# A change to a kernel

A Trainium2 kernel in raw Bass. Each change is traced through the code before it is run; then its result is given, and at the end why.

## The inputs

From the reference program:

~~~python
kernel_name = 'mk_prb_d1_jaxref_r4_38bd3c'
_drawn_inputs = setup_inputs
def setup_inputs(seed: int=0):
    np.random.seed(seed)
    _w = jnp.asarray
    def _L0_attn_setup():
        import jax, jax.numpy as jnp
        import numpy as np
        K_FACTOR = 0.5
        key = jax.random.key(seed)
        k1, k2, k3, k4 = jax.random.split(key, 4)
        B, S, H, I = (1, 512, 1024, 2752)
        x = jax.random.normal(k1, (B, S, H), dtype=jnp.float32)
        w_gate = jax.random.normal(k2, (I, H), dtype=jnp.float32) * 0.02
        w_up = jax.random.normal(k3, (I, H), dtype=jnp.float32) * 0.02
        w_down = jax.random.normal(k4, (H, I), dtype=jnp.float32) * 0.02
        return {'x': x, 'w_gate': w_gate, 'w_up': w_up, 'w_down': w_down}
    _L0_attn_in = _L0_attn_setup()
    def _L0_ffn_setup():
        import jax, jax.numpy as jnp
        import numpy as np
        HID, INT, LAT, NE, K = (1024, 2048, 512, 8, 2)
        LN_EPS = 1e-05
        def _layernorm(x, gamma, beta):
            mu = jnp.mean(x, axis=-1, keepdims=True)
            var = jnp.var(x, axis=-1, keepdims=True)
            return (x - mu) * jax.lax.rsqrt(var + LN_EPS) * gamma + beta
        key = jax.random.key(seed)
        ks = jax.random.split(key, 8)
        s = lambda d: 1.0 / np.sqrt(d)
        return {'hidden_states': jax.random.normal(ks[0], (4, 512, HID), jnp.float32), 'gate_w': jax.random.normal(ks[1], (HID, NE), jnp.float32) * s(HID), 'up_w': jax.random.normal(ks[2], (HID, INT), jnp.float32) * s(HID), 'down_w': jax.random.normal(ks[3], (INT, HID), jnp.float32) * s(INT), 'fc1_w': jax.random.normal(ks[4], (HID, LAT), jnp.float32) * s(HID), 'fc2_w': jax.random.normal(ks[5], (LAT, HID), jnp.float32) * s(LAT), 'expert_w': jax.random.normal(ks[6], (LAT, LAT), jnp.float32), 'ln_gamma': jnp.ones((HID,), jnp.float32), 'ln_beta': jnp.zeros((HID,), jnp.float32)}
    _L0_ffn_in = _L0_ffn_setup()
    _d = {'L0_attn_x': _L0_attn_in['x'], 'L0_attn_w_gate': _L0_attn_in['w_gate'], 'L0_attn_w_up': _L0_attn_in['w_up'], 'L0_attn_w_down': _L0_attn_in['w_down'], 'L0_ffn_gate_w': _L0_ffn_in['gate_w'], 'L0_ffn_up_w': _L0_ffn_in['up_w'], 'L0_ffn_down_w': _L0_ffn_in['down_w'], 'L0_ffn_fc1_w': _L0_ffn_in['fc1_w'], 'L0_ffn_fc2_w': _L0_ffn_in['fc2_w'], 'L0_ffn_expert_w': _L0_ffn_in['expert_w'], 'L0_ffn_ln_gamma': _L0_ffn_in['ln_gamma'], 'L0_ffn_ln_beta': _L0_ffn_in['ln_beta']}
    _x0 = _d['L0_attn_x']
    _d['L0_attn_x'] = jax.random.normal(jax.random.fold_in(jax.random.key(seed), 1), (4, 512, 1024), dtype=_x0.dtype)
    del _x0
    return _d
def setup_inputs(seed=0):
    import zlib
    import numpy as np
    out = dict(_drawn_inputs(seed))
    spreads = {'L0_ffn_ln_gamma': (1.0, 0.2), 'L0_ffn_ln_beta': (0.0, 0.1)}
    factors = {}
    for name, (base, spread) in spreads.items():
        noise = np.random.default_rng([zlib.crc32(name.encode()), seed]).standard_normal(out[name].shape)
        drawn = base * np.exp(spread * noise) if base else spread * noise
        out[name] = jnp.asarray(drawn.astype(out[name].dtype))
    for name, factor in factors.items():
        out[name] = (out[name] * factor).astype(out[name].dtype)
    return out
~~~

## The kernel

This version passes the check below. Parts that the changes do not touch are left out, as marked.

~~~python
from collections import namedtuple
from contextlib import ExitStack
import numpy as np
import concourse.bass as bass
from concourse import mybir
F32 = mybir.dt.float32
F32R = mybir.dt.float32r
I32 = mybir.dt.int32
U8 = mybir.dt.uint8
BF16 = mybir.dt.bfloat16
I16 = mybir.dt.int16
ALU = mybir.AluOpType
# ... lines 13 to 15 left out
N = 512
TOKENS, HID = 2048, 1024
# ... lines 18 to 23 left out
HALF = HK // 2
# ... lines 25 to 41 left out
PAIRS = [(("gate", 0), ("gate", 1)), (("gate", 2), ("gate", 3)), (("gate", GC - 2), ("up", GC - 2)),
         (("up", 0), ("up", 1)), (("up", 2), ("up", 3)),
         (("shared", 0), ("shared", 1)), (("shared", 2), ("shared", 3))]
FAST = [0, 5, 5, 5]
# ... lines 46 to 48 left out
UP_PAIR, SPILLED = 2, (3, 4)
PRODUCTS = ["A11 B11", "S2 T2", "A12 B21", "S1 T1", "S4 B22", "S3 T3", "A22 T4"]
# ... lines 51 to 75 left out
def products(p):
    return SHARED_PRODUCTS if p in SHARED_PAIRS else PRODUCTS
def _fast_pair(p):
    found = []
    for q, product in enumerate(products(p)):
        right = product.split()[1]
        for k in range(HALF):
# ... lines 83 to 86 left out
            found.append(Granule(("fast", p), HALF * q + k, ("fast", p, q), range(2), k == 0, k == HALF - 1, source))
# ... lines 88 to 90 left out
class Plan:
    def __init__(self, b):
        later = b > 0
        found = _plain(*_tail) if later else []
        for p in range(FAST[b] if later else FIRST_PAIRS):
# ... lines 96 to 102 left out
        if wide:
            found = found[:-sum(n for _, n in steps)]
# ... lines 105 to 107 left out
        elif later:
            at = [m for m, g in enumerate(found) if g.step in (("shared", 2), ("shared", 3))]
            found[at[0]:at[-1] + 1] = [found[m] for m in sorted(at, key=lambda m: (found[m].k // HALF, m))]
        self.sets = {_tail[0]: 0, **{("gate", c): c % 2 for c in range(2 * FIRST_PAIRS)}}
        self.sets.update({name: s % 2 for s, (name, n) in enumerate(steps, 1 if later else 0)})
        if wide:
            assert [self.sets[name] for name, n in steps] == [1, 0, 1, 0, 1, 0, 1, 0, 1]
# ... lines 115 to 126 left out
        shared_end = end["fast", SHARED_PAIRS[1], 6] if wide else end[("shared", 3)]
# ... lines 128 to 134 left out
        if later:
            del self.read_at[end[_tail[0]] + LAG]
            self.read_at[end[_tail[0]] + FAST_LAG] = _tail[0]
            last = self.fast_end = end["fast", FAST[b] - 1, len(PRODUCTS) - 1]
            self.fast_at = {end["fast", p, q] + FAST_LAG: (p, q) for p in range(FAST[b]) for q in range(len(PRODUCTS))
                            if end["fast", p, q] + FAST_LAG < last + 2}
            self.fast_at.update({last + 2: (FAST[b] - 1, 5), last + 3: (FAST[b] - 1, 6)})
            self.signs_at = {end["fast", p, q] + FAST_LAG + 3: (p, q) for p in range(UP_PAIR) for q in (5, 6)}
            self.signs_at[end["fast", UP_PAIR, 6] + FAST_LAG + 3] = (UP_PAIR, 6)
            first, second = (end["fast", p, 6] for p in SPILLED)
            self.up_signs_at = {first + FAST_LAG + 2: 0, first + FAST_LAG + 4: 1, second + 4: 2, second + 5: 3}
            if wide:
                for p in SHARED_PAIRS:
                    done = end["fast", p, 6]
                    self.fast_at.update({end["fast", p, q] + FAST_LAG: (p, q) for q in range(5)})
# ... lines 150 to 162 left out
            self.spill_at = {first + FAST_LAG + 3: 0, first + FAST_LAG + 5: 1, second + 6: 2, second + 7: 3}
        first = last + 7 if later else FIRST_SEARCH
        steps_at = [first + (4 if later else 8) * k for k in range(COUNTS + 2)]
        if wide:
            steps_at = [last + 6 + 7 * k // 2 for k in range(COUNTS + 2)]
            first = steps_at[0]
        self.mean_at = self.search_from = first
# ... lines 170 to 177 left out
        self.count_at = {first: -1, **self.search_at}
# ... lines 179 to 181 left out
        if wide:
            self.back_at = {end["fast", SHARED_PAIRS[1], q]: [c] for c, q in enumerate((2, 3, 4, 5))}
            read = {("up", c): out0 + at - 1 for c, at in enumerate((-1, 1, 3, 5))}
        elif later:
# ... lines 186 to 193 left out
        if wide:
            begun = self.start[("hidden", 3)]
            self.mask_at = dict(zip((begun + 3, begun + 4, out0, out0 + 4, out0 + 7, out0 + 9), GROUPS))
# ... lines 197 to 201 left out
        if later:
            self.turns_after = {out0 + at: turns for at, turns in (WIDE_TURNS if wide else LATER_TURNS).items()}
            self.turned_at = {m + 2: turns for m, turns in self.turns_after.items()}
# ... lines 205 to 226 left out
FIRST_SEARCH = 76
# ... lines 228 to 243 left out
def bank_of(b, key):
    if key[0] == "fast":
# ... lines 246 to 253 left out
    return 4 * PLANS[b].sets[key[:2]] + key[2]
# ... lines 255 to 271 left out
def filled(b, key):
    return FILLED[b, key]
# ... lines 274 to 276 left out
def granule_read(eng, granule_used, bank_filled, g):
    b, m = STREAM[g]
    granule = PLANS[b].granules[m]
    if granule.closes:
        eng.wait_ge(bank_filled, filled(b, (*granule.key, granule.tiles[-1])))
    else:
        eng.wait_ge(granule_used, USED[g])
# ... lines 284 to 303 left out
def scalar_his(m):
    return sum(1 for x in range(m + 1) if x not in GPSIMD_HI)
SLOT, BEFORE, LOADS, PHASE = [], [], [], {}
_last, _loads, _next = {}, [0] * (RING + EXTRA), 0
for _g, (_b, _m) in enumerate(STREAM):
    _fast = PLANS[_b].granules[_m].step[0] == "fast"
    _phase = [_p for _p in (0, *SHARED_PAIRS) if PLANS[_b].start.get(("fast", _p, 0)) == _m]
# ... lines 311 to 333 left out
    _stores[SLOT[_m]] += _g.source in LOADED_AGAIN
    STORES.append(_stores[SLOT[_m]])
    _s = _m % (2 * RAW) if _g.step[0] == "pair" else _m % RAW
    RAW_SLOT.append(_s)
    RAW_BEFORE.append(_last.get(_s))
    _last[_s] = _m
    _raws[_s] += 1
    RAW_LOADS.append(_raws[_s])
FIRST_MIXES = FIRST_PAIRS * HALF
LATE_SETS = {}
LATE_LOADS = [{at + 2 * i: (n, i) for n, (b, at) in LATE_SETS.items() for i in range(4) if b == c} for c in range(BLOCKS)]
LATE_AT = [{at + 11: n for n, (b, at) in LATE_SETS.items() if b == c} for c in range(BLOCKS)]
LATE_STORES = [{at + 14: n for n, (b, at) in LATE_SETS.items() if b == c} for c in range(BLOCKS)]
OWN_SETS = range(FIRST_MIXES, FIRST_MIXES + 3 * HALF)
OWN_FROM = {n: 42 + 10 * i for i, n in enumerate(OWN_SETS)}
OWN_LOADS = {at + i: (n, i) for n, at in OWN_FROM.items() for i in range(4)}
OWN_AT = {at + 7: n for n, at in OWN_FROM.items()}
OWN_STORES = {at + 8: n for n, at in OWN_FROM.items()}
# ... lines 352 to 362 stand in the diff
    return products(p)[q] == VECTOR_LO and p < SPILLED[0]
MIXED, POOL_LO, VECTOR_LOS = [], [], []
_pool, _vector = 0, 0
for _b, _m in STREAM:
    _g = PLANS[_b].granules[_m]
    if _g.source[0] == "mixed":
        if vector_makes(_g):
            _vector += 1
        else:
            _pool += 1
    MIXED.append(_pool + _vector)
    POOL_LO.append(_pool)
    VECTOR_LOS.append(_vector)
SUM_ORDER = [(1, 0), (1, 1), (2, 0), (2, 1), (4, 0), (4, 1), (3, 0), (3, 1)]
SUMS_HI_AT = [{}, {10: 4, 11: 3}, {10: 4, 11: 3}, {10: 4, 11: 3}]
SUMS_LO_AT = [{}, {10: 4, 11: 3}, {10: 4, 11: 3}, {10: 4, 11: 3}]
def sum_count(b, i, j):
    return len(SUM_ORDER) * (b - 1) + SUM_ORDER.index((i, j)) + 1
# ... lines 381 to 403 left out
def program(nc, x, w_gate, w_up, w_down, up_w, down_w, fc1_w, expert_w, fc2_w, gamma, beta, routed_w, y):
    ctx = ExitStack()
    with ctx:
# ... lines 407 to 410 left out
        def sem(name):
            return ctx.enter_context(nc.semaphore(name))
        split_w = nc.dram_tensor("split_w", (FIRST_PLAN.count, P, 2, N), F32, kind="Internal").ap()
        mixed_w = nc.dram_tensor("mixed_w", (len(PAIRS) * HALF, 4, P, N), F32, kind="Internal").ap()
# ... lines 415 to 424 left out
        rows = over("rows", [P, 2, HID], F32, rows_at)
# ... lines 426 to 459 left out
        shared_own = over("shared_own", [P, 4, N], F32, rows_at)
# ... lines 461 to 473 left out
        own = over("own", [P, 4, N], F32, more_at)
        first_own = over("first_own", [P, 4, N], F32, more_at + 2 * HID * 4)
# ... lines 476 to 494 left out
        place = sb("place", [P, 8], F32)
# ... lines 496 to 516 left out
        own_loaded = sem("own_loaded")
        own_mixes = sem("own_mixes")
        own_stored = sem("own_stored")
        late_stored = sem("late_stored")
        spilled = [sem(f"spilled{i}") for i in range(4)]
        up_back = [sem(f"up_back{i}") for i in range(4)]
        mixes_stored = [sem(f"mixes_stored{i}") for i in range(2)]
        mixed_hi = sem("mixed_hi")
        pool_lo = sem("pool_lo")
        vector_lo = sem("vector_lo")
        copied = sem("copied")
        summed = sem("summed")
        sums_hi = sem("sums_hi")
        sums_lo = sem("sums_lo")
        fast_silu = sem("fast_silu")
        up_signed = sem("up_signed")
        units_cut = sem("units_cut")
        units_made = sem("units_made")
        unit_summed = sem("unit_summed")
# ... lines 536 to 544 stand in the diff
        hi_ready = sem("hi_ready")
        lo_ready = sem("lo_ready")
        granule_used = sem("granule_used")
        bank_filled = sem("bank_filled")
        bank_emptied = [sem(f"bank_emptied{i}") for i in range(8)]
        operand_hi = sem("operand_hi")
        hidden_lo = sem("hidden_lo")
        silu_done = sem("silu_done")
        signs_done = sem("signs_done")
        mag_ready = sem("mag_ready")
        route_ready = sem("route_ready")
        search = sem("search")
        counted = sem("counted")
        squared = sem("squared")
        gpsimd_hi = sem("gpsimd_hi")
        first_loaded = [sem(f"first_loaded{k}") for k in range(LK)]
        first_hi = sem("first_hi")
        first_lo = sem("first_lo")
        routed_stored = sem("routed_stored")
# ... lines 564 to 573 left out
        def words_of(source):
            (kind, i), k = source
            if kind in ("gate", "up"):
                width = N if i < GC - 1 else TAIL + EXPERTS + TAIL
                src = w_gate if kind == "gate" else w_up
                return src[k * P:(k + 1) * P, i * N:i * N + width], width
# ... lines 580 to 587 left out
                return down_w[k * P:(k + 1) * P, i % 2 * N:(i % 2 + 1) * N], N
            k = CHUNKS[k]
            return w_down[k * P:(k + 1) * P, i * N:(i + 1) * N], N
        def width_of(granule):
            return N if granule.source[0] == "mixed" else words_of(granule.source)[1]
        def raw_of(m):
            s = RAW_SLOT[m]
            return raw[:, s, :] if s < RAW else raw_more[:, s - RAW, :]
        def slot_of(g):
            s = SLOT[g]
            return w[:, s, :, :] if s < RING else w_more[:, s - RING, :, :]
        def slot_free(eng, g):
            before = BEFORE[g]
            if before is not None:
                granule_read(eng, granule_used, bank_filled, before)
                if before < FIRST_PLAN.count and FIRST_PLAN.granules[before].source in LOADED_AGAIN:
                    eng.wait_ge(split_stored[SLOT[before]], 16 * STORES[before])
        def raw_here(eng, m):
            eng.wait_ge(raw_loaded[RAW_SLOT[m]], 16 * RAW_LOADS[m])
# ... lines 607 to 613 stand in the diff
        def rows_of(t):
            return rows[:, t % 2, :]
        block = ctx.enter_context(nc.Block())
        @block.sync
        def _(sp):
            def load_raw(m):
                granule = FIRST_PLAN.granules[m]
                src, width = words_of(granule.source)
                if granule.source == (("routed", 0), 0):
                    sp.wait_ge(routed_stored, 32)
                sp.dma_start(raw_of(m)[:, 0:width], src).then_inc(raw_loaded[RAW_SLOT[m]], 16)
            def store_split(m):
                width = width_of(FIRST_PLAN.granules[m])
                sp.dma_start(split_w[m, :, :, 0:width],
                             slot_of(m)[:, :, 0:width].bitcast(F32)).then_inc(split_stored[SLOT[m]], 16)
            def store_mixes(n):
                sp.wait_ge(mixes_made, 4 * n + 4)
                sp.dma_start(mixed_w[n].rearrange("i p n -> p i n"), mixes[n % 2][:, :, :])\
                  .then_inc(mixes_stored[n % 2], 16)
            def load_late_mix(n, i):
                p, k = n // HALF, n % HALF
                if n == FIRST_MIXES:
                    sp.wait_ge(mixes_made, 4 * FIRST_MIXES)
                else:
                    sp.wait_ge(late_stored, 64 * (n - FIRST_MIXES))
                src, width = words_of((PAIRS[p][i // 2], k + i % 2 * HALF))
                sp.dma_start(late_place(n, i), src).then_inc(late_loaded, 16)
            def store_late_mix(n, i):
                sp.wait_ge(late_mixes, 4 * (n - FIRST_MIXES) + 4)
                sp.dma_start(mixed_w[n, i], late_place(n, i)).then_inc(late_stored, 16)
            def load_own_mix(n, i):
                p, k = n // HALF, n % HALF
                if n > OWN_SETS[0]:
                    sp.wait_ge(own_stored, 16 * (n - OWN_SETS[0]))
                src, width = words_of((PAIRS[p][i // 2], k + i % 2 * HALF))
                sp.dma_start(own[:, i, :], src).then_inc(own_loaded, 16)
            def store_own_mix(n):
                sp.wait_ge(own_mixes, 4 * (n - OWN_SETS[0]) + 4)
                sp.dma_start(mixed_w[n].rearrange("i p n -> p i n"), own[:, :, :]).then_inc(own_stored, 16)
            def load_shared_mix(n, i):
# ... lines 654 to 668 stand in the diff
                sp.dma_start(gamma_all[:, :], gamma.to_broadcast([P, HID])).then_inc(consts_loaded, 16)
                sp.dma_start(beta_all[:, :], beta.to_broadcast([P, HID])).then_inc(consts_loaded, 16)
            def spill(b, c):
                sp.wait_ge(up_signed, SIGNED.index((b, c)) + 1)
                sp.dma_start(spilled_u[c], prod[:, 4 * c:4 * c + 4, :, :]).then_inc(spilled[c], 16)
            def load_back(b, c):
                sp.wait_ge(spilled[c], 16 * b)
                sp.dma_start(prod[:, 4 * c:4 * c + 4, :, :], spilled_u[c]).then_inc(up_back[c], 16)
            def load_slot(g):
                b, m = STREAM[g]
                granule = PLANS[b].granules[m]
                slot_free(sp, g)
# ... lines 681 to 692 stand in the diff
                    _, p, k, i = granule.source
                    n = p * HALF + k
# ... lines 695 to 701 stand in the diff
                        sp.wait_ge(late_stored, 64 * (n - FIRST_MIXES + 1))
                    sp.dma_start(slot_of(g)[:, 1, :].bitcast(F32), mixed_w[n, MIX_PLACE[i]]).then_inc(slot_loaded[SLOT[g]], 16)
                else:
                    width = width_of(granule)
                    sp.dma_start(slot_of(g)[:, :, 0:width].bitcast(F32),
                                 split_w[SOURCE_AT[granule.source], :, :, 0:width]).then_inc(slot_loaded[SLOT[g]], 16)
            def load_rows(b, t):
                sp.dma_start(rows_of(t), x[(b * TILES + t) * P:(b * TILES + t + 1) * P, :])\
                  .then_inc(rows_loaded[t % 2], 16)
            def store(b, i, t):
                s = slice(i * N, (i + 1) * N)
                bank, value = emptied(b, ("out", i, t))
                sp.wait_ge(bank_emptied[bank], value)
                sp.dma_start(y[(b * TILES + t) * P:(b * TILES + t + 1) * P, s], acc[:, t, s]).then_inc(stored, 16)
            for t in range(2):
                load_rows(0, t)
            for k in range(LK):
                sp.dma_start(expert_raw[:, k, :], expert_w[k * P:(k + 1) * P, :]).then_inc(first_loaded[k], 16)
                sp.dma_start(fc2_raw[:, k, :], fc2_w[k * P:(k + 1) * P, :]).then_inc(first_loaded[k], 16)
            for t in range(2, TILES):
                sp.wait_ge(bank_filled, FIRST_AT[("token", t - 2)] + 2)
# ... lines 723 to 730 left out
            def other_loads(b, m):
# ... lines 732 to 738 left out
                    load_own_mix(*OWN_LOADS[m])
                if b == 0 and m in OWN_STORES:
                    store_own_mix(OWN_STORES[m])
                if b < 2:
                    for n, i in SHARED_LOADS[b].get(m, []):
                        load_shared_mix(n, i)
                    if m in SHARED_STORES[b]:
                        store_shared_mix(SHARED_STORES[b][m])
                if m == (plan.norm_load if b else FIRST_NORM_LOAD):
                    load_norm(b)
                if b:
                    if m in plan.spill_at:
                        spill(b, plan.spill_at[m])
                    for c in plan.back_at.get(m, []):
                        load_back(b, c)
                for t in range(TILES):
                    if m == plan.residual_load[t]:
                        if t < 2:
# ... lines 757 to 763 stand in the diff
                    if m == plan.out1 + LAG + 2 + t:
                        store(b, 0, t)
                    if m == plan.tokens_load[t] and b + 1 < BLOCKS:
                        if t < 2:
                            sp.wait_ge(apply_step, b * 4 * TILES + 4 * (t + 3))
                        else:
                            sp.wait_ge(bank_filled, filled(b, ("token", t - 2, 1)))
                        load_rows(b + 1, t)
            for m in range(FIRST_PLAN.count):
                sp.wait_ge(lo_ready, m + 1)
                for later in range(m + 1, FIRST_PLAN.count):
                    if RAW_BEFORE[later] == m:
                        if m < 4 * FIRST_MIXES:
                            sp.wait_ge(mixes_made, 4 * (m // 4) + 4)
                        load_raw(later)
                if FIRST_PLAN.granules[m].source in LOADED_AGAIN:
                    store_split(m)
                if m - 5 in range(0, 4 * FIRST_MIXES, 4):
# ... lines 782 to 800 left out
        def _(pool):
# ... lines 802 to 812 left out
                    s = slice(h * N, (h + 1) * N)
                    pool.tensor_tensor(fc2[1][:, k, s], fc2_raw[:, k, s], fc2[0][:, k, s],
                                       ALU.subtract).then_inc(first_lo, 1)
            def sum_lo(b, i, j):
                columns = slice(j * P, (j + 1) * P)
                pool.wait_ge(summed, 8 * (b - 1) + 4 * j + 4)
                pool.wait_ge(sums_hi, sum_count(b, i, j))
                whole = sums_raw[i][:, :, columns] if i < 3 else {3: a11, 4: a12}[i][j][:, :, :]
                pool.tensor_tensor(sums[i][1][:, :, columns], whole, sums[i][0][:, :, columns],
                                   ALU.subtract).then_inc(sums_lo, 1)
            def lower_early(b, n):
                at = shared_round(b, n)
                hi, lo = UNIT_SLOT["A11"]
                pool.wait_ge(unit_summed, at * UNIT_SUMS + 1)
                pool.wait_ge(operand_hi, highs(b, "hidden", (2 * n + 1) * TILES))
                pool.tensor_tensor(unit_r[:, lo, :, :], unit_raw[:, lo, :, :], unit_r[:, hi, :, :],
                                   ALU.subtract).then_inc(early_lo, 1)
                hi, lo = SUM_SLOT["S3"]
                pool.wait_ge(unit_sum_hi, at * UNIT_HIS + 1)
# ... lines 832 to 840 stand in the diff
                pool.tensor_tensor(b22, b22, b11, ALU.subtract).then_inc(shared_mixes, 1)
                pool.wait_ge(shared_mixes, at + 3)
                pool.tensor_tensor(b21, b21, b22, ALU.subtract).then_inc(shared_mixes, 1)
            def late_mix(n):
                b11, b21, b12, b22 = (late_place(n, i) for i in range(4))
                at = 4 * (n - FIRST_MIXES)
                pool.wait_ge(late_loaded, 64 * (n - FIRST_MIXES + 1))
                pool.tensor_tensor(b11, b12, b11, ALU.subtract).then_inc(late_mixes, 1)
                pool.tensor_tensor(b12, b22, b12, ALU.subtract).then_inc(late_mixes, 1)
                pool.wait_ge(late_mixes, at + 1)
                pool.tensor_tensor(b22, b22, b11, ALU.subtract).then_inc(late_mixes, 1)
                pool.wait_ge(late_mixes, at + 3)
                pool.tensor_tensor(b21, b21, b22, ALU.subtract).then_inc(late_mixes, 1)
            for b in range(BLOCKS):
                plan = PLANS[b]
                for m in range(plan.count):
                    g = AT[b, m]
                    if b == 0:
                        width = width_of(plan.granules[m])
# ... lines 860 to 877 left out
                    if b == 1 and m in SHARED_AT[1]:
                        mix_second_shared(SHARED_AT[1][m])
# ... lines 880 to 906 left out
        def _(act):
# ... lines 908 to 925 left out
            def turn_tokens(t, fills, b):
                for h in range(2):
                    bank = banks[2 * (t % 2) + h][:, :].rearrange("p (k n) -> p k n", n=P)
                    act.wait_ge(bank_filled, fills[h])
# ... lines 930 to 944 left out
            def read_fast(b, p, q):
                c, d = (name[1] for name in PAIRS[p])
                for j in range(2):
                    key = ("fast", p, q, j)
                    bank, value = emptied(b, key)
                    if q == 0:
                        act.wait_ge(bank_filled, filled(b, key))
# ... lines 952 to 958 left out
                        act.activation(words, words, ACT.Silu).then_inc(fast_silu, 1)
            def cut_units(b, n, odd):
                if n == 0 and not odd:
                    for c in range(4):
                        act.wait_ge(spilled[c], 16 * b)
                if odd:
                    act.wait_ge(search, b * SEARCHES + PICKED + 2 * (TILES if n else EARLY_PICKS))
                for k in range(HALF):
                    words = banks[bank_of(b, ("hidden", 2 * n + odd, k))][:, :].rearrange("p (h n) -> p h n", h=2)
                    act.wait_ge(bank_filled, filled(b, ("hidden", 2 * n + odd, k)))
                    act.activation(unit_raw[:, 3:6:2, k, :] if odd else unit_raw[:, 1:8:6, k, :], words,
                                   ACT.Relu).then_inc(units_cut, 1)
            def upper_units(b, n, odd):
                for k in range(HALF):
                    act.wait_ge(units_made, shared_round(b, n) * 2 * HALF + odd * HALF + k + 1)
                    hi, words = ((unit_r[:, 2:5:2, k, :], unit_raw[:, 3:6:2, k, :]) if odd else
                                 (unit_r[:, 0, k, :], unit_raw[:, 1, k, :]))
                    act.activation(hi, words, ACT.Copy).then_inc(operand_hi, 1)
# ... lines 977 to 983 stand in the diff
                at = shared_round(b, n) * UNIT_SUMS
                act.wait_ge(unit_summed, at + UNIT_SUMS - 1)
                for name in ("S2", "S4"):
                    hi, lo = SUM_SLOT[name]
                    act.activation(unit_sums_r[:, hi, :, :], unit_sums[:, lo, :, :], ACT.Copy).then_inc(unit_sum_hi, 1)
                hi, lo = UNIT_SLOT["S1"]
                act.wait_ge(unit_summed, at + UNIT_SUMS)
                act.activation(unit_r[:, hi, :, :], unit_raw[:, lo, :, :], ACT.Copy).then_inc(unit_sum_hi, 1)
            def read_step(b, name):
                kind, i = name
                if kind == "latent" and b == 0:
                    act.wait_ge(stored, 16)
                    act.wait_ge(routed_stored, 32)
                if kind == "routed" and i == 0:
                    act.wait_ge(route_ready, (b + 1) * (TILES + 1))
                if kind == "routed" and i == 1:
                    act.wait_ge(bank_filled, filled(b, (*name, TILES - 1)))
                for t in range(TILES):
                    bank = bank_of(b, (*name, t))
                    if kind == "gate":
                        act.wait_ge(bank_filled, filled(b, (*name, t)))
# ... lines 1005 to 1012 left out
                    if kind == "latent":
                        act.wait_ge(bank_filled, filled(b, (*name, t)))
                        act.activation(latent[b][0][:, t, :], banks[bank][:, :], ACT.Copy).then_inc(operand_hi, 1)
                    if kind == "hidden":
# ... lines 1017 to 1022 left out
                        act.wait_ge(bank_filled, filled(b, (*name, t)))
                        act.activation(squares[:, i % 2 * TILES + t, :], banks[bank][:, :],
                                       ACT.Relu).then_inc(bank_emptied[bank], 1)
                    if kind == "shared":
                        act.wait_ge(bank_filled, filled(b, (*name, t)))
                        act.activation(acc[:, t, i * N:(i + 1) * N], banks[bank][:, :],
                                       ACT.Copy).then_inc(bank_emptied[bank], 1)
                    if kind == "routed":
                        act.wait_ge(bank_filled, filled(b, (*name, t)))
# ... lines 1032 to 1057 left out
            for b in range(BLOCKS):
                plan = PLANS[b]
                for m in range(plan.count):
# ... lines 1061 to 1093 left out
                    if m in plan.turn_tokens_at and b + 1 < BLOCKS:
                        t = plan.turn_tokens_at[m]
                        turn_tokens(t, [filled(b, ("token", t, h)) for h in range(2)], b + 1)
                    for i in plan.turned_at.get(m, []):
                        c, bank = CHUNKS[i], bank_of(b, ("turn", i))
                        act.wait_ge(bank_filled, filled(b, ("turn", i)))
# ... lines 1100 to 1105 left out
        def _(pe):
            def product(out, left, right, first, last):
                pe.matmul(out, left[0], right[0], start=first, stop=False)
# ... lines 1109 to 1113 left out
            def turn_token(t):
                for h in range(2):
# ... lines 1116 to 1118 left out
                    last.then_inc(bank_filled, 1)
            def turn_product(b, i):
# ... lines 1121 to 1125 left out
                last.then_inc(bank_filled, 1)
            def weights_here(b, m):
# ... lines 1128 to 1131 left out
                elif granule.source[0] != "mixed":
                    pe.wait_ge(slot_loaded[SLOT[g]], 16 * LOADS[g])
                elif vector_makes(granule):
# ... lines 1135 to 1137 left out
            def fast_granule(b, m):
# ... lines 1139 to 1148 left out
                elif granule.opens and left[0] == "S":
                    pe.wait_ge(sums_lo, sum_count(b, int(left[1]), 1))
                right = [slot_of(AT[b, m])[:, part, :] for part in range(2)]
                for j in range(2):
# ... lines 1153 to 1157 left out
                    elif left[0] == "S":
# ... lines 1159 to 1164 left out
                    if granule.closes:
                        last.then_inc(bank_filled, 1)
                if not granule.closes:
                    last.then_inc(granule_used, 1)
            def granule_product(b, m):
# ... lines 1170 to 1183 left out
                for t in range(TILES):
# ... lines 1185 to 1190 left out
                    elif kind in ("latent", "hidden"):
# ... lines 1192 to 1202 left out
                    if granule.closes:
                        last.then_inc(bank_filled, 1)
# ... lines 1205 to 1209 left out
            for kind, i in FIRST:
# ... lines 1211 to 1216 left out
                else:
                    for k in range(LK):
                        pe.wait_ge(first_lo, 2 * LK + k + 1 if i else 2 * k + 2)
                        for t in range(LK):
# ... lines 1221 to 1224 left out
                            if k == LK - 1:
                                last.then_inc(bank_filled, 1)
            for b in range(BLOCKS):
# ... lines 1228 to 1234 left out
                for m in range(plan.count):
                    if plan.granules[m].key[0] == "fast":
# ... lines 1237 to 1248 left out
        def _(dve):
            def moments(e, t, src):
                dve.wait_ge(norm_step, 5 * e + 1)
                for h in range(2):
                    dve.bn_stats(stats[:, t, h, :], src[:, h * N:(h + 1) * N]).then_inc(norm_step, 1)
# ... lines 1254 to 1294 left out
            def mix(n):
                b11, b21, b12, b22 = (raw_of(4 * n + i)[:, :] for i in range(4))
                t1, t2, t3, t4 = (mixes[n % 2][:, i, :] for i in MIX_PLACE)
                for i in range(4):
                    raw_here(dve, 4 * n + i)
                if n >= 2:
                    dve.wait_ge(mixes_stored[n % 2], 16 * (n // 2))
                dve.tensor_tensor(t1, b12, b11, ALU.subtract).then_inc(mixes_made, 1)
                dve.tensor_tensor(t3, b22, b12, ALU.subtract).then_inc(mixes_made, 1)
                dve.wait_ge(mixes_made, 4 * n + 1)
                dve.tensor_tensor(t2, b22, t1, ALU.subtract).then_inc(mixes_made, 1)
                dve.wait_ge(mixes_made, 4 * n + 3)
                dve.tensor_tensor(t4, b21, t2, ALU.subtract).then_inc(mixes_made, 1)
            def mix_own(n):
                b11, b21, b12, b22 = (own[:, i, :] for i in range(4))
                at = 4 * (n - OWN_SETS[0])
                dve.wait_ge(own_loaded, 64 * (n - OWN_SETS[0] + 1))
                dve.tensor_tensor(b11, b12, b11, ALU.subtract).then_inc(own_mixes, 1)
                dve.tensor_tensor(b12, b22, b12, ALU.subtract).then_inc(own_mixes, 1)
                dve.wait_ge(own_mixes, at + 1)
                dve.tensor_tensor(b22, b22, b11, ALU.subtract).then_inc(own_mixes, 1)
                dve.wait_ge(own_mixes, at + 3)
                dve.tensor_tensor(b21, b21, b22, ALU.subtract).then_inc(own_mixes, 1)
# ... lines 1318 to 1324 stand in the diff
                dve.tensor_tensor(b22, b22, b11, ALU.subtract).then_inc(shared_mixes, 1)
                dve.wait_ge(shared_mixes, at + 3)
                dve.tensor_tensor(b21, b21, b22, ALU.subtract).then_inc(shared_mixes, 1)
            def make_units(b, n, odd):
                at = shared_round(b, n)
                for k in range(HALF):
                    bank = bank_of(b, ("hidden", 2 * n + odd, k))
                    words = banks[bank][:, :].rearrange("p (h n) -> p h n", h=2)
                    out = unit_raw[:, 3:6:2, k, :] if odd else unit_raw[:, 1:8:6, k, :]
                    dve.wait_ge(units_cut, at * 2 * HALF + odd * HALF + k + 1)
                    dve.scalar_tensor_tensor(out=out, in0=words, scalar=0.0, in1=out, op0=ALU.max,
                                             op1=ALU.mult).then_inc(bank_emptied[bank], 1)
                    value = emptied(b, ("hidden", 2 * n + odd, k))[1]
                    dve.wait_ge(bank_emptied[bank], value)
                    dve.sem_inc(units_made, 1)
                if not odd:
                    return
                a12, a22, s3 = unit_raw[:, 3, :, :], unit_raw[:, 5, :, :], unit_sums[:, EARLY_RAW, :, :]
                s4 = unit_sums[:, SUM_SLOT["S4"][1], :, :]
# ... lines 1344 to 1366 left out
            def early_sum(b, n):
                if n == 0:
                    dve.wait_ge(bank_filled, filled(b, ("routed", 1, TILES - 1)))
                dve.tensor_tensor(unit_sums[:, EARLY_RAW, :, :], unit_raw[:, 1, :, :], unit_raw[:, 7, :, :],
                                  ALU.subtract).then_inc(unit_summed, 1)
            def read_shared(b, p, q):
                for j in range(2):
                    bank, value = emptied(b, ("fast", p, q, j))
                    dve.wait_ge(bank_filled, filled(b, ("fast", p, q, j)))
                    if q or p > SHARED_PAIRS[0]:
                        added = ("fast", p, q - 1, j) if q else ("fast", p - 1, 6, j)
# ... lines 1378 to 1388 left out
            def read_fast(b, p, q):
                left, right = (results_of(name) for name in PAIRS[p])
                for j in range(2):
                    key = ("fast", p, q, j)
# ... lines 1393 to 1397 left out
                    dve.wait_ge(bank_filled, filled(b, key))
                    other, other_value = emptied(b, ("fast", p, made_by, j))
# ... lines 1400 to 1422 left out
            def sign_up(b, g):
# ... lines 1424 to 1426 left out
                for j in range(2):
                    for q in (4, 5) if side else (2, 6):
                        bank, value = emptied(b, ("fast", p, q, j))
# ... lines 1430 to 1438 left out
            def read_step(b, name):
                kind, i = name
                if kind == "gate":
                    read_gate(b, i)
                    if i == GC - 1:
# ... lines 1444 to 1446 left out
                        for t in range(TILES):
                            bank = bank_of(b, ("gate", GC - 1, t))
                            for ks, ns, first in ((GK - 2, slice(0, P), TAIL + EXPERTS),
                                                  (GK - 1, slice(0, LAST), TAIL + EXPERTS + P)):
                                ins = dve.scalar_tensor_tensor(
                                    out=prod[:, ks, t, ns], in0=positive[:, ks, t, ns], scalar=-1.0,
                                    in1=banks[bank][:, first:first + ns.stop], op0=ALU.add, op1=ALU.mult)
                                ins.then_inc(bank_emptied[bank] if ks == GK - 1 else kept, 1)
                for t in range(TILES):
# ... lines 1456 to 1462 left out
                    if kind == "routed" and b and not WIDE[b]:
                        dve.wait_ge(bank_filled, filled(b, key))
# ... lines 1465 to 1469 left out
                    if kind == "shared" and (b == 0 or i > 1):
                        dve.wait_ge(bank_filled, filled(b, key))
# ... lines 1472 to 1475 left out
                    if kind == "up":
                        dve.wait_ge(bank_filled, filled(b, key))
# ... lines 1478 to 1544 left out
            def choose(b):
                at = b * SEARCHES + PICKED + 2 * TILES
                dve.wait_ge(search, at)
                dve.tensor_tensor(chosen[:, :, :], place[:, None, :].to_broadcast([P, TILES, 8]),
# ... lines 1549 to 1565 left out
            def drop_ties(b):
                choose(b)
                dve.drain()
                excess = sum(dve.value_load(ties[q:q + 1, 0:1], min_val=0, max_val=1) for q in range(0, P, 32))
# ... lines 1570 to 1622 left out
            def mask(b, g):
                ks = slice(4 * g, min(4 * g + 4, GK))
                for t in range(TILES):
                    if (b, g) in SIGNED and g < 4:
                        dve.wait_ge(up_back[g], 16 * b)
                    elif (b, g) in SIGNED:
# ... lines 1629 to 1637 left out
            def add_out(b, i):
                for t in range(TILES):
                    bank = bank_of(b, ("out", i, t))
                    dve.wait_ge(bank_filled, filled(b, ("out", i, t)))
# ... lines 1642 to 1658 left out
            def first_copy(h):
                for t in range(LK):
                    dve.wait_ge(bank_filled, FIRST_AT[("weights", h)] + t + 1)
# ... lines 1662 to 1667 left out
            for i in range(8):
                dve.memset(place[:, i:i + 1], float(i - NEAR if i < 7 else 100)).then_inc(constants_set, 1)
# ... lines 1670 to 1680 left out
            for b in range(BLOCKS):
                plan = PLANS[b]
                for m in range(plan.count):
# ... lines 1684 to 1692 left out
                    if b == 0 and m in SHARED_AT[0]:
                        mix_first_shared(SHARED_AT[0][m])
# ... lines 1695 to 1702 left out
                    elif b and m in plan.fast_at and plan.fast_at[m][1]:
# ... lines 1704 to 1737 left out
                    for t in range(TILES):
                        if m == plan.norm_at[t]:
                            for i in range(2):
                                key = ("fast", SHARED_PAIRS[1], 5 + i, t % 2) if WIDE[b] else ("routed", i, t)
# ... lines 1742 to 1763 left out
def kernel(**inputs):
    import concourse.bacc as bacc
    from concourse.bass_utils import run_bass_kernel_spmd
    a = {k: np.asarray(v) for k, v in inputs.items()}
# ... lines 1768 to 1778 left out
    args = [nc.dram_tensor(f"{k}_dram", v.shape, F32, kind="ExternalInput").ap() for k, v in arrays.items()]
# ... lines 1780 to 1782 left out
    r = run_bass_kernel_spmd(nc, [{f"{k}_dram": np.ascontiguousarray(v) for k, v in arrays.items()}], core_ids=[0])
    return r.results[0]["y_dram"].reshape(a["L0_attn_x"].shape)
~~~

## The check

Each version is built for the chip and then run in the instruction-level simulator with its race detector on. The run must end, and the outputs must be finite and agree with the reference within bounds. A version can fail by a data race, a semaphore race, a deadlock, NaN or inf, wrong values, a read of memory that it has not written, or a refusal by the build. The simulator fills memory that was never written with NaN and refuses most reads of bytes that still belong to an earlier tile.

## Change 1, to the kernel above

~~~diff
--- before.py
+++ after.py
@@ -352,11 +352,15 @@
 FIRST_NORM_LOAD = 164
 SHARED_SETS = range(SHARED_PAIRS[0] * HALF, (SHARED_PAIRS[1] + 1) * HALF)
 FIRST_SHARED, SECOND_SHARED = SHARED_SETS[:HALF], SHARED_SETS[HALF:]
-SHARED_FROM = [dict(zip(FIRST_SHARED, (148, 158, 176, 192))), dict(zip(SECOND_SHARED, (149, 156, 163, 170)))]
+SHARED_FROM = [dict(zip(FIRST_SHARED, (148, 158, 188, 198))), dict(zip(SECOND_SHARED, (148, 150, 159, 161)))]
 SHARED_LOADS = [{at + i: [(n, i)] for n, at in SHARED_FROM[0].items() for i in range(4)},
                 {at + i: [(n, 2 * i), (n, 2 * i + 1)] for n, at in SHARED_FROM[1].items() for i in range(2)}]
-SHARED_AT = [{at + 7: n for n, at in SHARED_FROM[0].items()}, {at + 3: n for n, at in SHARED_FROM[1].items()}]
-SHARED_STORES = [{at + 8: n for n, at in SHARED_FROM[0].items()}, {at + 5: n for n, at in SHARED_FROM[1].items()}]
+SHARED_AT = [{at + 7: n for n, at in SHARED_FROM[0].items()}, {at + 5: n for n, at in SHARED_FROM[1].items()}]
+SHARED_STORES = [{at + 8: n for n, at in SHARED_FROM[0].items()}, {at + 8: n for n, at in SHARED_FROM[1].items()}]
+ROWS_SETS = SECOND_SHARED[1::2]
+SHARED_PLACE = {n: "first" if n in FIRST_SHARED else "rows" if n in ROWS_SETS else "more" for n in SHARED_SETS}
+def shared_turn(n):
+    return sum(1 for i in SHARED_SETS if i <= n and SHARED_PLACE[i] == SHARED_PLACE[n])
 MIX_PLACE = [0, 3, 2, 1]
 def vector_makes(granule):
     _, p, q = granule.key
@@ -536,9 +540,9 @@
         unit_sum_hi = sem("unit_sum_hi")
         units_lo = sem("units_lo")
         early_lo = sem("early_lo")
-        shared_loaded = sem("shared_loaded")
+        shared_loaded = {place: sem(f"shared_loaded_{place}") for place in dict.fromkeys(SHARED_PLACE.values())}
         shared_mixes = sem("shared_mixes")
-        shared_stored = sem("shared_stored")
+        shared_stored = {place: sem(f"shared_stored_{place}") for place in dict.fromkeys(SHARED_PLACE.values())}
         rows_loaded = [sem(f"rows_loaded{i}") for i in range(2)]
         consts_loaded = sem("consts_loaded")
         ident_ready = sem("ident_ready")
@@ -607,7 +611,12 @@
         def late_place(n, i):
             return raw_more[:, i, :]
         def shared_place(n):
-            return first_own if n in FIRST_SHARED else shared_own
+            return first_own if n in FIRST_SHARED else shared_own if n in ROWS_SETS else own
+        def sets_away(eng, sets):
+            for place in shared_stored:
+                turns = [shared_turn(n) for n in sets if SHARED_PLACE[n] == place]
+                if turns:
+                    eng.wait_ge(shared_stored[place], 16 * max(turns))
         def results_of(name):
             kind, c = name
             return (mag if kind == "gate" else prod)[:, 4 * c:4 * c + 4, :, :]
@@ -654,15 +663,17 @@
                 p, k = n // HALF, n % HALF
                 if n == FIRST_SHARED[0]:
                     sp.wait_ge(masked, TILES)
-                elif n != SECOND_SHARED[0]:
-                    sp.wait_ge(shared_stored, 16 * (n - SHARED_SETS[0]))
+                elif n in FIRST_SHARED:
+                    sp.wait_ge(shared_stored[SHARED_PLACE[n]], 16 * (shared_turn(n) - 1))
+                elif n in SECOND_SHARED[:2]:
+                    sp.wait_ge(bank_filled, filled(1, ("fast", FAST[1] - 1, len(PRODUCTS) - 1, 1)))
                 else:
-                    sp.wait_ge(bank_filled, filled(1, ("fast", FAST[1] - 1, len(PRODUCTS) - 1, 1)))
+                    sp.wait_ge(shared_stored[SHARED_PLACE[n]], 16 * (shared_turn(n) - 1))
                 src, width = words_of((PAIRS[p][i // 2], k + i % 2 * HALF))
-                sp.dma_start(shared_place(n)[:, i, :], src).then_inc(shared_loaded, 16)
+                sp.dma_start(shared_place(n)[:, i, :], src).then_inc(shared_loaded[SHARED_PLACE[n]], 16)
             def store_shared_mix(n):
                 sp.wait_ge(shared_mixes, 4 * (n - SHARED_SETS[0]) + 4)
-                sp.dma_start(mixed_w[n].rearrange("i p n -> p i n"), shared_place(n)[:, :, :]).then_inc(shared_stored, 16)
+                sp.dma_start(mixed_w[n].rearrange("i p n -> p i n"), shared_place(n)[:, :, :]).then_inc(shared_stored[SHARED_PLACE[n]], 16)
             def load_norm(b):
                 if b == 0:
                     sp.wait_ge(own_stored, 16 * len(OWN_SETS))
@@ -681,12 +692,14 @@
                 if SLOT[g] >= RING and m < PHASE[b, 0] + RING + EXTRA:
                     sp.wait_ge(apply_step, b * 4 * TILES)
                     if b == 1:
-                        sp.wait_ge(shared_stored, 16 * len(FIRST_SHARED))
+                        sets_away(sp, FIRST_SHARED)
                 for n, p in enumerate(SHARED_PAIRS):
                     if WIDE[b] and SLOT[g] >= RING and m in range(PHASE[b, p], PHASE[b, p] + RING + EXTRA):
                         if n == 0:
                             sp.wait_ge(search, b * SEARCHES + searched(COUNTS - 1) + NV)
                             sp.wait_ge(counted, (b + 1) * (COUNTS + 1) * NS)
+                            if b == 1:
+                                sets_away(sp, SHARED_SETS)
                         else:
                             sp.wait_ge(masked, (b * GC + 1) * TILES)
                 if granule.source[0] == "mixed":
@@ -695,7 +708,7 @@
                     if n < FIRST_MIXES:
                         sp.wait_ge(mixes_stored[n % 2], 16 * (n // 2 + 1))
                     elif n in SHARED_SETS:
-                        sp.wait_ge(shared_stored, 16 * (n - SHARED_SETS[0] + 1))
+                        sp.wait_ge(shared_stored[SHARED_PLACE[n]], 16 * shared_turn(n))
                     elif n in OWN_SETS:
                         sp.wait_ge(own_stored, 16 * (n - OWN_SETS[0] + 1))
                     else:
@@ -757,7 +770,7 @@
                             final = ("fast", SHARED_PAIRS[1], 6, 1) if WIDE[b] else ("shared", 3, TILES - 1)
                             sp.wait_ge(bank_filled, filled(b, final if b else ("routed", 1, TILES - 1)))
                             if b == 1:
-                                sp.wait_ge(shared_stored, 16 * len(SHARED_SETS))
+                                sets_away(sp, SHARED_SETS)
                         else:
                             sp.wait_ge(apply_step, b * 4 * TILES + 4 * (t - 1))
                         load_rows(b, t)
@@ -832,9 +845,9 @@
                 pool.tensor_tensor(unit_sums_r[:, lo, :, :], unit_sums[:, EARLY_RAW, :, :], unit_sums_r[:, hi, :, :],
                                    ALU.subtract).then_inc(early_lo, 1)
             def mix_second_shared(n):
-                b11, b21, b12, b22 = (shared_own[:, i, :] for i in range(4))
+                b11, b21, b12, b22 = (shared_place(n)[:, i, :] for i in range(4))
                 at = 4 * (n - SHARED_SETS[0])
-                pool.wait_ge(shared_loaded, 64 * (n - SHARED_SETS[0] + 1))
+                pool.wait_ge(shared_loaded[SHARED_PLACE[n]], 64 * shared_turn(n))
                 pool.tensor_tensor(b11, b12, b11, ALU.subtract).then_inc(shared_mixes, 1)
                 pool.tensor_tensor(b12, b22, b12, ALU.subtract).then_inc(shared_mixes, 1)
                 pool.wait_ge(shared_mixes, at + 1)
@@ -977,7 +990,7 @@
             def upper_early_sum(b, n):
                 act.wait_ge(unit_summed, shared_round(b, n) * UNIT_SUMS + 1)
                 if b == 1 and n == 0:
-                    act.wait_ge(shared_stored, 16 * len(SHARED_SETS))
+                    sets_away(act, SHARED_SETS)
                 act.activation(unit_sums_r[:, SUM_SLOT["S3"][0], :, :], unit_sums[:, EARLY_RAW, :, :],
                                ACT.Copy).then_inc(unit_sum_hi, 1)
             def upper_late_sums(b, n):
@@ -1318,7 +1331,7 @@
             def mix_first_shared(n):
                 b11, b21, b12, b22 = (first_own[:, i, :] for i in range(4))
                 at = 4 * (n - SHARED_SETS[0])
-                dve.wait_ge(shared_loaded, 64 * (n - SHARED_SETS[0] + 1))
+                dve.wait_ge(shared_loaded[SHARED_PLACE[n]], 64 * shared_turn(n))
                 dve.tensor_tensor(b11, b12, b11, ALU.subtract).then_inc(shared_mixes, 1)
                 dve.tensor_tensor(b12, b22, b12, ALU.subtract).then_inc(shared_mixes, 1)
                 dve.wait_ge(shared_mixes, at + 1)
~~~

### Trace

1. The diff, in order.
 - Schedule constants: block 0 sets start at 148, 158, 188, 198; block 1 sets start at 148, 150, 159, 161, mixed at +5 and stored at +8. New names `ROWS_SETS`, `SHARED_PLACE`, `shared_turn`.
 - `shared_loaded` and `shared_stored` become one semaphore per place: "first", "rows", "more".
 - `shared_place` now also returns `own`; `sets_away` is added.
 - `load_shared_mix` and `store_shared_mix`: waits and increments per place.
 - `load_slot`: the waits are rewritten, and a new `sets_away(sp, SHARED_SETS)` precedes the extra slots of the first shared pair in block 1.
 - Residual loads, `mix_second_shared`, `upper_early_sum` and `mix_first_shared`: waits rewritten.

2. Sizes. HID is 1024, so HK is 8 and `HALF` is 4. The last two entries of `PAIRS`, 5 and 6, are the shared pairs, so `SHARED_SETS` is 20..27, FIRST is 20..23 and SECOND is 24..27. `SECOND_SHARED[1::2]` is 25 and 27. Places: 20..23 "first", 24 and 26 "more", 25 and 27 "rows". Turns: first 1..4, more 1, 2, rows 1, 2. The dictionary of three semaphores is built from these, so every lookup has its key.

3. Do any trip numbers collide in block 1? Loads fall at 148, 149 (24), 150, 151 (25), 159, 160 (26), 161, 162 (27), all distinct, two parts each. Mixes fall at 153, 155, 164, 166 and stores at 156, 158, 167, 169. Block 0 loads are 148–151, 158–161, 188–191, 198–201, mixes 155, 165, 195, 205, stores 156, 166, 196, 206. No key overwrites another.

4. Does block 0 reach 206? The steps suggest 32 pair granules, 16 gate, 40 up, 8 latent, 32 hidden, 32 shared, 8 routed and 44 out, about 212. The exact list is left out, but this estimate puts 206 inside `range(FIRST_PLAN.count)`. Every set keeps the old distances of 7 and 8, so the relation between sync loads and vector mixes holds.

5. Is the first-set chain sound? Set 21 waits `shared_stored["first"]` >= 16*(2-1) = 16, set 22 waits 32, set 23 waits 48. The vector engine waits `shared_loaded["first"]` >= 64, 128, 192, 256. A later load is issued only after the previous store has landed in full, so each wait has one set of increments that can meet it.

6. Is the second-set chain sound? Sets 24 and 25 both wait on the last fast bank of pair 4. Then 24 raises only the "more" semaphore and 25 only "rows". That matters, because the Trainium skill's DMA page warns that two DMAs in flight on one semaphore can fill each other's count; here the two buffers have separate ones. GpSimd waits 64 for 24, 64 for 25, then 128 for each of 26 and 27. Set 26 waits `shared_stored["more"]` >= 16, so 24's store has read `own` before the overwrite; 27 does the same on "rows".

7. `shared_mixes` stays a single semaphore. Formerly set 25 was loaded only after 24's store; now GpSimd can issue 24's last subtraction and 25's first back to back. Could `pool.wait_ge(shared_mixes, at + 1)` be met wrongly? For 24 `at` is 16: its increments are 17, 18, 19, 20; for 25 they are 21..24. All come from one engine, which the Trainium skill's PSUM page calls strict FIFO, so 21 means set 24's last and set 25's first are done. The vector engine's increments 1..16 precede: sync waits for 16 in `store_shared_mix(23)` before it issues the block 1 loads on which GpSimd waits.

8. The cores of GpSimd are not a barrier for each other. Each subtraction reads and writes the same partitions, though, and sets 24 and 25 use different buffers. The true dependences, b22 on b11 and b21 on b22, keep their waits at `at + 1` and `at + 3`.

9. What else lives under `own`? It is at `more_at`, 4*512*4 = 8192 bytes per partition, and `first_own` begins at `more_at + 2 * HID * 4`, also 8192, so the two abut. Block 0's `load_norm` waits for `own_stored` in full before loading gamma and beta (2*4096 bytes), which suggests these share `own`'s bytes. Their block 0 readers finish before the `apply_step` wait of 16 that precedes block 1's extra slots in sync's program order.

10. Do the extra slots `w_more` still hold fast weights when set 24 is loaded? `sp.wait_ge(bank_filled, filled(1, ("fast", FAST[1] - 1, len(PRODUCTS) - 1, 1)))` is raised by the closing matmul of pair 4, and matmuls complete in program order. Those reads are over.

11. Does the search keep scratch there? Block 1's search starts near 153, during 24's stay, and the slot loads wait on `search` and `counted`, so some scratch is in that region. In block 0 the search starts from 76 while `OWN_LOADS` runs from 42 to 155, so `own` and the search already coexist; only `first_own` waits `masked`. That points to scratch in the second part. The overlay lines themselves are left out.

12. The next writer of `own`'s bytes is the shared phase of `w_more`. Before it stands `sets_away(sp, SHARED_SETS)`: first 64, rows 32, more 32. Could sync reach that wait before issuing store 27 at 169, and so hang? Block 1 has 8 tail and 140 fast granules, ending near 147; latent and at least two hidden steps, 24 granules, come before the shared products, so the phase begins near 172 or later. The lookahead and the order of loading are left out; a very early prefetch would hang here. The same load waits for all the counting steps of the search, which run 3.5 granules apart from about 153, which also argues for a late position.

13. Readers of `rows`: residual loads call `sets_away(sp, SHARED_SETS)`, and ScalarE does so before `upper_early_sum` in block 1. Both cover 27, now stored at 169, earlier than the old 175. Block 1's `load_norm` has no wait of its own, but follows the shared-phase slot loads, whose wait covers `own`.

14. Mixed reads from DRAM: set 24 waits "more" 16, 26 waits 32, 25 waits "rows" 16, 27 waits 32, and 20..23 wait 16..64. Each is the count of its own store. Subtractions in SBUF on GpSimd are legal, and every operand is loaded before it is read.

15. Weighing. No wait was lost and every new count agrees with its increments. The riskiest new access is the load of set 24 into `own` in block 1; the fast-end `bank_filled` wait closes it on the near side and `sets_away` before the shared-phase slots on the far side. What remains is a possible hang at that new sync wait and an unseen tenant of `own`; neither is shown by printed lines. The forecast is a pass.

Verdict before the run: it passes the check (chance of passing: 75 in 100).

### Result

The version passed the check.

## Why change 1 passed

A near version failed with a semaphore race:

~~~text
SemaphoreRace: Pool (I-4030) waits for semaphore $156 shared_loaded >= 320, which can be met by SP (I-1390) (incremented it to 272), SP (I-1392) (incremented it to 288), SP (I-1396) (incremented it to 304), SP (I-1398) (incremented it to 320) and also by SP (I-1396) (incremented it to 304), SP (I-1398) (incremented it to 320), SP (I-1402) (incremented it to 336), SP (I-1404) (incremented it to 352): on hardware the wait may pass after either.
~~~

From that version to this one (the hunks that bear on the fault; 7 others are left out):

~~~diff
--- before.py
+++ after.py
@@ -359,4 +359,7 @@
 SHARED_STORES = [{at + 8: n for n, at in SHARED_FROM[0].items()}, {at + 8: n for n, at in SHARED_FROM[1].items()}]
 ROWS_SETS = SECOND_SHARED[1::2]
+SHARED_PLACE = {n: "first" if n in FIRST_SHARED else "rows" if n in ROWS_SETS else "more" for n in SHARED_SETS}
+def shared_turn(n):
+    return sum(1 for i in SHARED_SETS if i <= n and SHARED_PLACE[i] == SHARED_PLACE[n])
 MIX_PLACE = [0, 3, 2, 1]
 def vector_makes(granule):
@@ -538,7 +541,7 @@
         units_lo = sem("units_lo")
         early_lo = sem("early_lo")
-        shared_loaded = sem("shared_loaded")
+        shared_loaded = {place: sem(f"shared_loaded_{place}") for place in dict.fromkeys(SHARED_PLACE.values())}
         shared_mixes = sem("shared_mixes")
-        shared_stored = sem("shared_stored")
+        shared_stored = {place: sem(f"shared_stored_{place}") for place in dict.fromkeys(SHARED_PLACE.values())}
         rows_loaded = [sem(f"rows_loaded{i}") for i in range(2)]
         consts_loaded = sem("consts_loaded")
@@ -657,14 +665,14 @@
                     sp.wait_ge(masked, TILES)
                 elif n in FIRST_SHARED:
-                    sp.wait_ge(shared_stored, 16 * (n - SHARED_SETS[0]))
+                    sp.wait_ge(shared_stored[SHARED_PLACE[n]], 16 * (shared_turn(n) - 1))
                 elif n in SECOND_SHARED[:2]:
                     sp.wait_ge(bank_filled, filled(1, ("fast", FAST[1] - 1, len(PRODUCTS) - 1, 1)))
                 else:
-                    sp.wait_ge(shared_stored, 16 * (n - SHARED_SETS[0] - 1))
+                    sp.wait_ge(shared_stored[SHARED_PLACE[n]], 16 * (shared_turn(n) - 1))
                 src, width = words_of((PAIRS[p][i // 2], k + i % 2 * HALF))
-                sp.dma_start(shared_place(n)[:, i, :], src).then_inc(shared_loaded, 16)
+                sp.dma_start(shared_place(n)[:, i, :], src).then_inc(shared_loaded[SHARED_PLACE[n]], 16)
             def store_shared_mix(n):
                 sp.wait_ge(shared_mixes, 4 * (n - SHARED_SETS[0]) + 4)
-                sp.dma_start(mixed_w[n].rearrange("i p n -> p i n"), shared_place(n)[:, :, :]).then_inc(shared_stored, 16)
+                sp.dma_start(mixed_w[n].rearrange("i p n -> p i n"), shared_place(n)[:, :, :]).then_inc(shared_stored[SHARED_PLACE[n]], 16)
             def load_norm(b):
                 if b == 0:
@@ -840,5 +848,5 @@
                 b11, b21, b12, b22 = (shared_place(n)[:, i, :] for i in range(4))
                 at = 4 * (n - SHARED_SETS[0])
-                pool.wait_ge(shared_loaded, 64 * (n - SHARED_SETS[0] + 1))
+                pool.wait_ge(shared_loaded[SHARED_PLACE[n]], 64 * shared_turn(n))
                 pool.tensor_tensor(b11, b12, b11, ALU.subtract).then_inc(shared_mixes, 1)
                 pool.tensor_tensor(b12, b22, b12, ALU.subtract).then_inc(shared_mixes, 1)
~~~

Sets 24 and 25 now load without waiting for each other: `elif n in SECOND_SHARED[:2]:` gives both only the `bank_filled` wait. What keeps this right is a semaphore per place: `.then_inc(shared_loaded[SHARED_PLACE[n]], 16)` raises "more" for 24 and "rows" for 25, and GpSimd waits `64 * shared_turn(n)` on its own.

The near version used one `shared_loaded`. After the first sets' 256, set 24's four loads (I-1390, I-1392, I-1396, I-1398) bring it to 320, GpSimd's wait for 24. The message's alternative leaves out I-1390 and I-1392 and counts I-1402 and I-1404, by issue order likely 25's first two. The wait could then pass before 24's parts 0 and 1, b11 and b21, had landed. The rule is in the message and in the Trainium skill's DMA page: two buffers in flight must not share one completion semaphore when a wait asks for only one of them, though the four loads of one set may, since the wait asks for all four.

The kernel before the change was protected by `sp.wait_ge(shared_stored, 16 * (n - SHARED_SETS[0]))`: 25 was not loaded until 24 had been mixed and stored. The near version's single `shared_stored` likely carried the same hazard, with 26 waiting for 80 while the stores of 24 and 25 could both be in flight; not run as a separate fault.

The trace in hindsight. Step 6 decided it: separate buffers on separate semaphores, with the fill-in hazard named that the near version's message reports. Step 13 is wrong to head its list "Readers of `rows`": `load_rows` writes `rows`, so what `sets_away` guards there is a later write over 27's buffer, and the wait it describes is right. Step 15's "No wait was lost" is too broad: 25 no longer waits for 24's store, nor 26 for 25's, nor 27 for 26's, and the second buffer together with a semaphore per place is what makes those waits unneeded. The 320 in that message is 64 times 5, which agrees with step 2's place of set 24 as the fifth set, and with `HALF` as 4.

Steps 4, 9, 11, 12 and 13 rested on left-out lines or estimates: the granule count, the overlay at `more_at`, the search scratch, the lookahead and `plan.norm_load`. The pass settles, for the simulator, step 12's doubt of a hang at `sets_away(sp, SHARED_SETS)` and step 15's of an unseen tenant of `own`. It settles nothing of this for the chip.

To carry over. When a change lets two DMA loads or stores that used to be serialized be in flight together, check that each buffer has its own completion semaphore, or that no increment outside a wait's count can help to meet it, and that each wait's count is recounted for its semaphore alone.
